# A change to a kernel

A Trainium2 kernel in raw Bass. Each change is traced through the code before it is run; then its result is given, and at the end why.

## The inputs

The reference program's inputs, by name, type and shape:

~~~text
x: float32 [32, 64, 256]
ctx_512: float32 [32, 64, 64]
L0_attn_conv_w: float32 [256, 1, 4]
L0_attn_conv_b: float32 [256]
L0_attn_x_proj_w: float32 [160, 256]
L0_attn_dt_proj_w: float32 [256, 128]
L0_attn_dt_proj_b: float32 [256]
L0_attn_A_log: float32 [256, 16]
L0_attn_D_param: float32 [256]
L0_xattn_Wq: float32 [2048, 256]
L0_xattn_w_kc_q: float32 [16, 128, 192]
L0_xattn_w_kc_kv: float32 [16, 128, 64]
L0_xattn_W_qr: float32 [16, 192, 64]
L0_xattn_W_kr: float32 [16, 64, 64]
L0_xattn_Wo: float32 [256, 2048]
L0_ffn_gate_w: float32 [8, 256]
L0_ffn_w1: float32 [8, 256, 176]
L0_ffn_w2: float32 [8, 176, 256]
L0_ffn_w3: float32 [8, 256, 176]
L0_ffn_sw1: float32 [256, 176]
L0_ffn_sw2: float32 [176, 256]
L0_ffn_sw3: float32 [256, 176]
~~~

## The kernel

This version passes the check below. Parts that the changes do not touch are left out, as marked.

~~~python
import numpy as np
import concourse.bass as bass
import concourse.mybir as mybir
from contextlib import ExitStack
P = 128
D = 256
KD = D // P
T_ALL, SEQ = 2048, 64
GT = 512
NG = T_ALL // GT
TT = GT // P
NB = GT // SEQ
NBP = NB // 2
NS, RANK, TAPS = 16, 128, 4
H, DC, DQ, R = 16, 64, 192, 64
HP = H // 2
QT = 2 * DQ // P
E, HID = 8, 176
MT = -(-((E + 1) * HID) // P)
# ... lines 20 to 29 stand in the diff
SPLIT_N = 4
UNIT_N = 4
TAIL_YT, TAIL_X1, TAIL_N = 2, 4, 4
# ... lines 33 to 36 left out
FFN_N = 2
def before(g, per, s, depth):
    return g * per + max(0, s + 1 - depth)
CREDIT = {"sync": {"out_done": 16},
          "tensor": dict.fromkeys(["pe_hu", "pe_ctx", "pe_sc", "pe_w2", "pe_qp", "pe_at", "pe_comb", "pe_y",
                                   "pe_qb"], 1),
          "scalar": dict.fromkeys(["act_g", "act_hq", "act_b"], 1),
          "gpsimd": dict.fromkeys(["pool_at", "pool_act", "pool_hc", "kv"], 1),
          "vector": dict.fromkeys(["x2_ready", "ffn", "unit", "tail"], 1)}
CREDIT_OF = {name: c for names in CREDIT.values() for name, c in names.items()}
class Sems(dict):
    def at(self, name, n):
        return self[name], n + CREDIT_OF.get(name, 0)
class Steps:
    def __init__(self, eng, s, name, per):
        self.eng, self.s, self.name, self.per, self.k, self.base = eng, s, name, per, 0, 0
    def start(self, round_):
        assert self.k in (0, self.per), (self.k, self.per)
        self.base, self.k = round_ * self.per, 0
        return self
    def mark(self, instruction):
        self.k += 1
        instruction.then_inc(self.s[self.name], 1)
    def at(self, k):
        return self.s.at(self.name, self.base + k)
    def link(self, instruction):
        self.mark(instruction)
        self.eng.wait_ge(*self.at(self.k))
def build(nc, a, out):
# ... lines 66 to 68 left out
    with ctx:
        def sb(name, shape, dt=f32):
            return ctx.enter_context(nc.sbuf_tensor(name, shape, dt))
        def sem(name):
            return ctx.enter_context(nc.semaphore(name))
        ident = sb("ident", [P, P])
        sel_bc = sb("sel_bc", [96, 2 * NS, P], bf16)
# ... lines 76 to 87 left out
        minus_half = sb("minus_half", [P, TT])
        wf = sb("wf", [P, KD, H * DQ])
        n_mat = sb("n_mat", [P, HP, 2, 4, DC])
        u_mat = sb("u_mat", [P, HP, D])
# ... lines 92 to 95 left out
        x2 = sb("x2", [P, TT, D])
        ln_stats = [sb(f"ln_stats{k}", [P, TT, 6]) for k in range(3)]
        ln_mv = [sb(f"ln_mv{k}", [P, TT, 2]) for k in range(3)]
        ln_s = [sb(f"ln_s{k}", [P, 3, TT]) for k in range(3)]
# ... lines 100 to 105 left out
        h = sb("h", [P, KD, GT])
        hc = sb("hc", [P, 2, KD, GT])
        b_sb = sb("b_sb", [P, 2, GT])
        c_sb = sb("c_sb", [P, 2, GT])
        bc_parts = sb("bc_parts", [96, GT], bf16)
        xn1 = h[:, :, :].rearrange("p k t -> p (k t)").rearrange("p (t d) -> p t d", t=TT)
# ... lines 112 to 114 left out
        bc_hi = sb("bc_hi", [96, GT], bf16)
# ... lines 116 to 121 left out
        xn2 = h[:, :, :].rearrange("p k t -> p (k t)").rearrange("p (t d) -> p t d", t=TT)
        hq = sb("hq", [P, KD, GT])
        kr = sb("kr", [P, NB, DC])
        kr_t = sb("kr_t", [P, NB, DC])
        bd = sb("bd", [P, NB, P])
        kb = sb("kb", [P, NB, P])
        region = sb("region", [P, 9728])
        at = [0]
        def part(n, start=None):
            if start is not None:
                at[0] = start
            s = region[:, at[0]:at[0] + n]
# ... lines 134 to 136 left out
        wq_in = part(H * D, 0).rearrange("p (h d) -> p h d", h=H)
        wkq_in = part(H * DQ).rearrange("p (h d) -> p h d", h=H)
        wo_in = part(H * D, 0).rearrange("p (h d) -> p h d", h=H)
        wkv_in = part(H * DC).rearrange("p (h d) -> p h d", h=H)
        wkr_in = part(H * DC).rearrange("p (h d) -> p h d", h=H)
        wqr_in = part(H * DQ).rearrange("p (h d) -> p h d", h=H)
        prod = part(QT * 2 * GT, 0).rearrange("p (t c n) -> p t c n", t=QT, c=2)
        ctx_t = part(HP * GT).rearrange("p (h n) -> p h n", h=HP)
        qp = part(GT)
        sh = part(GT).rearrange("p (g l) -> p g l", l=SEQ)
        ex = part(GT).rearrange("p (g l) -> p g l", l=SEQ)
        at_t = part(GT).rearrange("p (b s) -> p b s", b=NBP)
        sm_s = sb("sm_s", [P, 3, NB])
# ... lines 150 to 156 stand in the diff
        g_bf = sb("g_bf", [P, 2, TT, E], bf16)
        comb = sb("comb", [P, TT, 96])
        comb_t = sb("comb_t", [96, GT], bf16)
        bank = [ctx.enter_context(nc.psum_tensor(f"bank{i}", [P, GT], f32)) for i in range(8)]
# ... lines 161 to 166 stand in the diff
            pe_z act_z softplus act_e act_ln pe_bc act_c act_b act_da unit pool_hc pe_y
            tail pe_yt pe_x2t act_hq
            kv pe_kv act_kb pe_qb prod_done pe_qp act_qp pe_sc softmax act_ex pool_at pe_at act_at pe_ctx
            act_ctx pe_wo x2_ready pe_x3t act_x3t pe_logit act_ge gate pe_comb act_comb pe_hu pe_g act_tf
            ffn act_g pool_act pe_w2 pe_prep1 pe_prep2 pe_prep3 prep1_out prep2_out prep3_out""".split()
        s = Sems((n, sem(n)) for n in names)
        block = ctx.enter_context(nc.Block())
        LN_SEM = [("ln1", "pow1"), ("ln2", "pow2"), ("ln3", "pow3")]
        @block.sync
        def _(sp):
# ... lines 177 to 180 left out
            def load_x(g):
                sp.wait_ge(*s.at("tail", g * TAIL_N))
                load("ld_x", x_raw[:, :, :], a["x"][bass.ds(g * GT, GT), :].rearrange("(n p) d -> p n d", p=P))
            def load_ctx(g):
                sp.wait_ge(*s.at("kv", g * KV_N))
                src = a["ctx"][bass.ds(g * GT, GT), :].rearrange("(b l) d -> l b d", l=SEQ)
                for dup in range(2):
                    load("ld_c", kr[dup * SEQ:(dup + 1) * SEQ, :, :], src)
            def stream_w13(g):
                for m in range(MT):
                    sp.wait_ge(*s.at("pe_hu", before(g, MT, m, RING)))
# ... lines 192 to 200 left out
            load("ld_mix", sel_bc[:, :, :], a["sel_bc"])
# ... lines 202 to 207 left out
            load("ld_prep1", wq_in, a["wq"])
            load("ld_prep1", wkq_in, a["wkq"])
            load("ld_w2", w2[:, :, :], a["w2"])
            sp.wait_ge(*s.at("pe_prep1", H))
            load("ld_prep2", wo_in, a["wo"])
            load("ld_prep2", wkv_in, a["wkv"])
            load("ld_prep2", wkr_in[0:R], a["wkr"])
            load("ld_prep2", wkr_in[R:2 * R], a["wkr"])
            load("ld_prep2", wqr_in, a["wqr"])
            def store(g):
                sp.wait_ge(*s.at("x2_ready", (g + 1) * 4))
                sp.dma_start(out[bass.ds(g * GT, GT), :].rearrange("(n p) d -> p n d", p=P),
                             x2[:, :, :]).then_inc(s["out_done"], 16)
# ... lines 221 to 229 left out
        def _(pool):
            for name, c in CREDIT["gpsimd"].items():
                pool.sem_inc(s[name], c)
            for k, (t, val) in enumerate([
                    (conv_in[:, :, :, 0:TAPS - 1], 0.0),
                    (minus_half[:, :], -0.5),
                    (bd[0:SEQ, :, SEQ:], 0.0), (bd[SEQ:, :, 0:SEQ], 0.0),
                    (da[:, :, :, 0:GT:SEQ], 0.0),
                    (n_mat[:, :, :, 1:3, :], 0.0),
                    (comb[:, :, :], 0.0)]):
                nc.gpsimd.memset(t, val).then_inc(s["mem_set"], 1)
                pool.wait_ge(*s.at("mem_set", k + 1))
            nc.gpsimd.memset(comb[:, :, E:E + 1], 0.5).then_inc(s["mem_set"], 1)
# ... lines 243 to 251 stand in the diff
                pool.wait_ge(*s.at("ld_c", (g + 1) * 32))
                pool.wait_ge(*s.at("pe_ctx", g * HP))
                cos = rope_k[:, 0:1, :].to_broadcast([P, NB, DC])
                for lo in (0, DC // 2):
                    hi = DC // 2 - lo
                    kv.mark(nc.gpsimd.tensor_tensor(
                        kr_t[:, :, lo:lo + DC // 2], kr[:, :, hi:hi + DC // 2],
                        rope_k[:, 1:2, lo:lo + DC // 2].to_broadcast([P, NB, DC // 2]), ALU.mult))
                pool.wait_ge(*kv.at(2))
                kv.link(nc.gpsimd.tensor_tensor(kr[:, :, :], kr[:, :, :], cos, ALU.mult))
                for rows, cols in ((slice(0, SEQ), slice(0, DC)), (slice(SEQ, P), slice(DC, P))):
                    kv.link(nc.gpsimd.tensor_tensor(bd[rows, :, cols], kr[rows], kr_t[rows], ALU.add))
            def unit(g, n):
                pool.wait_ge(*s.at("unit", (g * NS + n) * UNIT_N + 4))
                pool.wait_ge(*s.at("act_c", g * NS + n + 1))
                pool.wait_ge(*s.at("pe_y", before(g, NS, n, 2)))
                c = c_sb[:, n % 2:n % 2 + 1, :].to_broadcast([P, KD, GT])
                nc.gpsimd.tensor_tensor(hc[:, n % 2], h[:, :, :], c, ALU.mult).then_inc(s["pool_hc"], 1)
            def norm(g, p):
# ... lines 271 to 273 left out
                nc.gpsimd.tensor_tensor(sh, ex, inv, ALU.mult).then_inc(s["pool_at"], 1)
            def ffn_tile(g, m):
                n = g * MT + m
                pool.wait_ge(*s.at("ffn", (n + 1) * FFN_N))
                pool.wait_ge(*s.at("act_g", n + 1))
                nc.gpsimd.tensor_tensor(act_h[:, m, :], th_f[:, m % 2, :], gw[:, m % 2, :],
                                        ALU.mult).then_inc(s["pool_act"], 1)
# ... lines 281 to 283 left out
            for n in range(NS):
                unit(0, n)
            rstd(1, 0)
            def body(g, ahead):
                n = 0
                if ahead:
                    rstd(0, g + 1)
                for p in range(HP):
                    norm(g, p)
                    for _ in range(UNITS_AFTER_PAIR[p] if ahead else 0):
                        unit(g + 1, n)
                        n += 1
                rstd(2, g)
                for m in range(MT):
                    ffn_tile(g, m)
                    for _ in range(UNITS_AFTER_TILE[m] if ahead else 0):
                        unit(g + 1, n)
                        n += 1
                if ahead:
# ... lines 303 to 308 left out
        def _(act):
            for name, c in CREDIT["scalar"].items():
                act.sem_inc(s[name], c)
            def evict(dst, src, name):
                nc.scalar.activation(dst, src, ACT.Copy).then_inc(s[name], 1)
            act.wait_ge(*s.at("ld_mix", 7 * 16))
            nc.scalar.activation(a_neg[:, :, :], a_neg[:, :, :], ACT.Exp).then_inc(s["a_ready"], 1)
            def front_conv_in(g):
                act.wait_ge(*s.at("pe_x1t", g + 1))
                for k in range(KD):
                    evict(conv_in[:, k, :, TAPS - 1:], y_ps[k][:, :].rearrange("p (b t) -> p b t", b=NB),
# ... lines 320 to 323 left out
            def front_proj(g):
                act.wait_ge(*s.at("pe_proj", 2 * g + 1))
                evict(dt_raw, px[:, :], "act_dt_raw")
                act.wait_ge(*s.at("pe_proj", 2 * g + 2))
                evict(bc_hi[:, :], y_ps[0][0:96, :], "act_bc_hi")
                evict(bc_parts[0:32, :], y_ps[0][0:32, :], "act_bc_part")
# ... lines 330 to 333 left out
                                         bias=dt_b[:, k:k + 1]).then_inc(s["act_z"], 1)
            def front_log(g):
                act.wait_ge(*s.at("softplus", g * SP_N + SP_M))
# ... lines 337 to 343 stand in the diff
                for k in range(KD):
                    dst = da[:, n % 2, k, :].rearrange("p (b t) -> p b t", b=NB)[:, :, 1:]
                    src = dt_[:, k, :].rearrange("p (b t) -> p b t", b=NB)[:, :, 1:]
                    nc.scalar.activation(dst, src, ACT.Exp, scale=a_neg[:, k, n:n + 1]).then_inc(s["act_da"], 1)
                act.wait_ge(*s.at("pe_bc", (g * NS + n) * 2 + 1))
                act.wait_ge(*s.at("pool_hc", before(g, NS, n, 2)))
# ... lines 350 to 355 stand in the diff
                for k in range(KD):
                    evict(hq[:, k, :], y_ps[k][:, :], "act_hq")
# ... lines 358 to 364 stand in the diff
                act.wait_ge(*s.at("pe_qp", n + 1))
                act.wait_ge(*s.at("pe_sc", n))
                evict(qp, r2[:, :], "act_qp")
            def pair_at(g, p):
# ... lines 369 to 371 left out
                evict(at_t, r3[:, :].rearrange("p (b s) -> p b s", b=NBP), "act_at")
# ... lines 373 to 377 left out
            def pair_ctx(g, p):
# ... lines 379 to 382 left out
                evict(ctx_t[:, p, :], r3[:, :], "act_ctx")
            def ffn_tile(g, m):
                n = g * MT + m
                act.wait_ge(*s.at("pe_hu", n + 1))
                act.wait_ge(*s.at("pool_act", before(g, MT, m, 2)))
                nc.scalar.activation(th_f[:, m % 2, :], hu_ps[m % 2][0][:, :], ACT.Tanh,
                                     scale=0.5).then_inc(s["act_tf"], 1)
            def ffn_gate(g, m):
                n = g * MT + m
                act.wait_ge(*s.at("pe_g", n + 1))
                act.wait_ge(*s.at("pool_act", before(g, MT, m, 2)))
                evict(gw[:, m % 2, :], r3[:, :], "act_g")
            act.wait_ge(*s.at("a_ready", 1))
            nc.scalar.mul(a_neg[:, :, :], a_neg[:, :, :], -1.0).then_inc(s["a_ready"], 1)
            act.wait_ge(*s.at("a_ready", 2))
            front_conv_in(0)
            front_tanh(0)
# ... lines 400 to 428 stand in the diff
                        pair_at(g, p - 1)
                    if ahead and p == 0:
                        front_conv_in(g + 1)
                    pair_exp(g, p)
                    if ahead and p == 0:
                        front_tanh(g + 1)
                    if ahead and p == 1:
# ... lines 436 to 438 left out
                    if ahead and p == 1:
                        front_z(g + 1)
                        front_log(g + 1)
                    for _ in range(UNITS_AFTER_PAIR[p] if ahead else 0):
                        unit(g + 1, n)
# ... lines 444 to 452 stand in the diff
                for m in range(MT):
                    ffn_tile(g, m)
                    if m == 1:
                        act.wait_ge(*s.at("pe_comb", g + 1))
                        evict(comb_t[:, :], r3[0:96, :], "act_comb")
                    if m:
                        ffn_gate(g, m - 1)
                    for _ in range(UNITS_AFTER_TILE[m] if ahead else 0):
                        unit(g + 1, n)
                        n += 1
# ... lines 463 to 468 stand in the diff
        @block.vector
        def _(dve):
            for name, c in CREDIT["vector"].items():
                dve.sem_inc(s[name], c)
            V = nc.vector
            dve.wait_ge(*s.at("ld_mix", 7 * 16))
            V.tensor_scalar(conv_w[:, :, :], conv_w[:, :, :], 0.5, None, ALU.mult).then_inc(s["conv_scaled"], 1)
# ... lines 476 to 499 stand in the diff
                dve.wait_ge(*s.at("ld_x", (g + 1) * 16))
                layernorm(0, g, x_raw, xn1)
            conv = Steps(dve, s, "conv", CONV_N)
            def front_conv(g):
                conv.start(g)
                dve.wait_ge(*s.at("act_conv_in", (g + 1) * KD))
                for j in range(TAPS):
                    for k in range(KD):
                        o = acc[:, k, :].rearrange("p (b t) -> p b t", b=NB)
                        i_ = conv_in[:, k, :, j:j + SEQ]
                        if j:
                            dve.wait_ge(*conv.at(KD * (j - 1) + k + 1))
                            conv.mark(V.scalar_tensor_tensor(out=o, in0=i_, scalar=conv_w[:, k, j:j + 1], in1=o,
                                                             op0=ALU.mult, op1=ALU.add))
                        else:
                            conv.mark(V.tensor_scalar(o, i_, conv_w[:, k, 0:1], conv_b[:, k:k + 1],
                                                      ALU.mult, ALU.add))
                dve.wait_ge(*s.at("act_tanh", g + 1))
                V.scalar_tensor_tensor(out=xc[:, :, :], in0=th_c, scalar=1.0, in1=acc[:, :, :],
                                       op0=ALU.add, op1=ALU.mult).then_inc(s["xc_ready"], 1)
            split = Steps(dve, s, "bc_split", SPLIT_N)
            soft = Steps(dve, s, "softplus", SP_N)
            def front_split(g):
# ... lines 523 to 525 left out
                split.link(V.tensor_tensor(bc_r, y_ps[0][0:96, :], bc_hi[:, :], ALU.subtract))
                split.mark(V.tensor_copy(bc_parts[32:64, :], bc_r[32:64, :]))
                split.link(V.tensor_copy(bc_hi[64:96, :], bc_r[64:96, :]))
                split.mark(V.tensor_tensor(bc_parts[64:96, :], bc_r[64:96, :], bc_hi[64:96, :], ALU.subtract))
            def front_abs(g):
                soft.start(g)
                dve.wait_ge(*s.at("act_z", (g + 1) * KD))
                soft.mark(V.scalar_tensor_tensor(out=sp_e[:, :, :], in0=zs, scalar=-1.0, in1=zs,
                                                 op0=ALU.mult, op1=ALU.min))
            def front_dt(g):
                dve.wait_ge(*s.at("act_e", g + 1))
                soft.link(V.tensor_scalar(sp_c, sp_e[:, :, :], 1.0, -1.0, ALU.add, ALU.add))
                soft.link(V.tensor_tensor(sp_c, sp_e[:, :, :], sp_c, ALU.subtract))
                dve.wait_ge(*s.at("act_ln", g + 1))
                soft.link(V.tensor_tensor(sp_c, sp_ln[:, :, :], sp_c, ALU.add))
                e, series = sp_e[:, :, :], u[:, :, :]
                soft.link(V.tensor_scalar(series, e, -1 / 4, 1 / 3, ALU.mult, ALU.add))
                soft.link(V.tensor_tensor(series, series, e, ALU.mult))
# ... lines 544 to 554 left out
            steps = Steps(dve, s, "unit", UNIT_N)
            def unit(g, n):
                steps.start(g * NS + n)
                dve.wait_ge(*s.at("act_b", g * NS + n + 1))
                b = b_sb[:, n % 2:n % 2 + 1, :].to_broadcast([P, KD, GT])
                steps.mark(V.tensor_tensor(v[:, :, :], u[:, :, :], b, ALU.mult))
                dve.wait_ge(*s.at("act_da", (g * NS + n + 1) * KD))
                d3 = da[:, n % 2].rearrange("p k (b t) -> p (k b) t", b=NB)[:, :, 1:]
                steps.mark(V.tensor_scalar(d3, d3, LOG_FLOOR, None, ALU.max))
                dve.wait_ge(*steps.at(1))
                steps.mark(V.tensor_scalar(v[:, :, :], v[:, :, :], LOG_FLOOR, None, ALU.max))
                dve.wait_ge(*steps.at(3))
                dve.wait_ge(*s.at("pool_hc", before(g, NS, n, 1)))
                steps.link(V.tensor_tensor_scan(h[:, :, :].rearrange("p k t -> p (k t)"),
                                                da[:, n % 2].rearrange("p k t -> p (k t)"),
                                                v[:, :, :].rearrange("p k t -> p (k t)"),
                                                0.0, ALU.mult, ALU.add))
            tail_s = Steps(dve, s, "tail", TAIL_N)
            def tail(g):
                tail_s.start(g)
                dve.wait_ge(*s.at("pe_y", (g + 1) * NS))
# ... lines 576 to 584 left out
            def products(g, p):
# ... lines 586 to 589 left out
                for t in range(QT):
                    dve.wait_ge(*s.at("pe_qb", n * QT + t + 1))
                    for c in range(2):
                        tab = rope_q[:, c, t, :].unsqueeze(1).to_broadcast([P, NB, SEQ])
                        V.tensor_tensor(prod[:, t, c, :].rearrange("p (b s) -> p b s", b=NB),
                                        q_ps[t][:, :].rearrange("p (b s) -> p b s", b=NB), tab,
                                        ALU.mult).then_inc(s["prod_done"], 1)
# ... lines 597 to 613 left out
            def route(g):
# ... lines 615 to 618 left out
                step, tt = gate.link, V.tensor_tensor
# ... lines 620 to 640 left out
                step(tt(gt[6][:, :, :], gt[3][:, :, :], gt[4][:, :, :], ALU.add))
                step(V.tensor_copy(g_bf[:, 0], gt[6][:, :, :]))
                step(tt(gt[1][:, :, :], gt[6][:, :, :], g_bf[:, 0], ALU.subtract))
                dve.wait_ge(*s.at("pe_comb", g))
                gate_hi = V.tensor_copy(comb[:, :, 0:E], g_bf[:, 0])
                gate.mark(gate_hi)
                gate.link(V.tensor_copy(g_bf[:, 1], gt[1][:, :, :]))
                return tt
            def route_parts(g):
                gate.mark(V.tensor_copy(comb[:, :, 32:32 + E], g_bf[:, 1]))
                gate.mark(V.tensor_tensor(comb[:, :, 64:64 + E], gt[1][:, :, :], g_bf[:, 1], ALU.subtract))
            f = Steps(dve, s, "ffn", FFN_N)
            def ffn_tile(g, m):
                f.start(g * MT + m)
                dve.wait_ge(*s.at("act_tf", g * MT + m + 1))
                hb, ub = hu_ps[m % 2]
                th = th_f[:, m % 2, :]
                f.link(V.scalar_tensor_tensor(out=th, in0=th, scalar=1.0, in1=hb[:, :], op0=ALU.add, op1=ALU.mult))
                f.mark(V.tensor_tensor(th, th, ub[:, :], ALU.mult))
# ... lines 660 to 664 left out
            for n in range(NS):
                unit(0, n)
            tail(0)
            def body(g, ahead):
                n = 0
                products(g, 0)
                if ahead:
                    front_ln(g + 1)
                for p in range(HP):
# ... lines 674 to 676 left out
                    if ahead and p == 2:
                        front_dt(g + 1)
                    softmax_sum(g, p)
                    if ahead and p == 0:
                        front_conv(g + 1)
                    if ahead and p == 1:
                        front_split(g + 1)
                        front_abs(g + 1)
# ... lines 685 to 698 stand in the diff
                    ffn_tile(g, m)
                    for _ in range(UNITS_AFTER_TILE[m] if ahead else 0):
                        unit(g + 1, n)
                        n += 1
# ... lines 703 to 709 stand in the diff
                body(i, True)
            body(NG - 1, False)
        @block.tensor
        def _(pe):
            for name, c in CREDIT["tensor"].items():
                pe.sem_inc(s[name], c)
            mm = nc.tensor.matmul
            def group(b, pairs, name=None):
                for i_, (l, r) in enumerate(pairs):
# ... lines 719 to 732 stand in the diff
                pe.wait_ge(*s.at("xc_ready", g + 1))
                pe.wait_ge(*s.at("act_conv_in", (g + 1) * KD))
                pe.wait_ge(*s.at("act_b", g * NS))
                group(px[:, :], [(xp_dt[:, k, :], xc[:, k, :]) for k in range(KD)], "pe_proj")
                group(y_ps[0][0:96, :], [(xp_bc[:, k, :], xc[:, k, :]) for k in range(KD)], "pe_proj")
            def front_z(g):
                pe.wait_ge(*s.at("act_dt_raw", g + 1))
                pe.wait_ge(*s.at("act_bc_part", g + 1))
                pe.wait_ge(*s.at("bc_split", g * SPLIT_N + 1))
                for k in range(KD):
                    group(y_ps[k][:, :], [(dtw[:, k * P:(k + 1) * P], dt_raw)], "pe_z" if k == KD - 1 else None)
            def y_sum(g, n):
                pe.wait_ge(*s.at("pool_hc", g * NS + n + 1))
                if n == 0:
                    pe.wait_ge(*s.at("act_z", (g + 1) * KD))
                for k in range(KD):
# ... lines 749 to 763 stand in the diff
                    for k in range(KD):
                        at_ = (t % 2) * D + k * P
                        last = nc.tensor.transpose(y_ps[t // 2][:, at_:at_ + P], yt[:, k, t * P:(t + 1) * P],
# ... lines 767 to 789 stand in the diff
                    group(q_ps[t][:, :], [(wf[:, k, c:c + P], hq[:, k, :]) for k in range(KD)], "pe_qb")
            def latent_query(g, p):
                n = g * HP + p
# ... lines 793 to 795 left out
                else:
                    pe.wait_ge(*s.at("act_kb", (g + 1) * 2))
                todo = [(t, c) for t in range(2) for c in range(2)]
                for i_, (t, c) in enumerate(todo):
                    for hd in range(2):
                        blk, tile = (t, t) if hd == 0 else (2 + t, 1 + t)
                        last = mm(r2[hd * DC:(hd + 1) * DC, :], n_mat[:, p, c, blk, :], prod[:, tile, c, :],
                                  start=i_ == 0, stop=i_ == len(todo) - 1)
                last.then_inc(s["pe_qp"], 1)
            def scores(g, p):
                n = g * HP + p
                pe.wait_ge(*s.at("act_qp", n + 1))
                if p == 0:
                    pe.wait_ge(*s.at("act_kb", (g + 1) * 2))
                for bp in range(NBP):
                    for o in range(2):
                        b = 2 * bp + o
                        last = mm(r2[o * SEQ:(o + 1) * SEQ, bp * P:(bp + 1) * P], qp[:, b * SEQ:(b + 1) * SEQ],
                                  kb[:, b, :], start=bp == 0, stop=bp == NBP - 1, skip_group_check=True)
                last.then_inc(s["pe_sc"], 1)
            def weights_t(g, p):
# ... lines 817 to 821 left out
                for bp in range(NBP):
                    last = nc.tensor.transpose(r3[:, bp * P:(bp + 1) * P], w[:, bp, :], ident[:, :])
                last.then_inc(s["pe_at"], 1)
            def context(g, p):
                n = g * HP + p
                pe.wait_ge(*s.at("act_at", n + 1))
                for b in range(NB):
                    last = mm(r3[:, b * SEQ:(b + 1) * SEQ], bd[:, b, :],
# ... lines 830 to 841 stand in the diff
                    last.then_inc(s["pe_wo"], 1)
            def ffn_up(g, m):
                n = g * MT + m
                slot = m % RING
                pe.wait_ge(*s.at(f"ld_w13_{slot}", (g * len(range(slot, MT, RING)) + m // RING + 1) * 16))
                if m == 0:
                    pe.wait_ge(*s.at("act_x3t", (g + 1) * KD))
                if m >= 2:
                    pe.wait_ge(*s.at("ffn", (n - 1) * FFN_N))
                for w, b in enumerate(hu_ps[m % 2]):
                    group(b[:, :], [(w13[:, m % RING, w, k, :], x3t[:, k, :]) for k in range(KD)],
                          "pe_hu" if w else None)
            def ffn_gate(g, m):
                n = g * MT + m
# ... lines 856 to 859 left out
                group(r3[:, :], [(sel_comb[:, m, :], comb_t[:, :])], "pe_g")
            def ffn_down(g, m):
                n = g * MT + m
                pe.wait_ge(*s.at("pool_act", n + 1))
# ... lines 864 to 870 stand in the diff
            pe.wait_ge(*s.at("ld_const", 96))
            pe.wait_ge(*s.at("ld_mix", 7 * 16))
# ... lines 873 to 889 stand in the diff
                    rows = slice(c * R, (c + 1) * R)
                    wqr = wqr_in[rows, 2 * p:2 * p + 2, :].rearrange("p h q -> p (h q)")
                    for blk, (tile, hd) in enumerate(((0, 0), (1, 0), (1, 1), (2, 1))):
                        last = mm(bank[3 + 2 * c + p % 2][:, blk * DC:(blk + 1) * DC],
# ... lines 894 to 919 stand in the diff
                        weights_t(g, p - 1)
                    scores(g, p)
                    if ahead and p == 0:
                        front_x1t(g + 1)
                    if ahead and p == 1:
# ... lines 925 to 929 left out
                    if ahead and p == 1:
                        front_z(g + 1)
                    for _ in range(UNITS_AFTER_PAIR[p] if ahead else 0):
# ... lines 933 to 944 stand in the diff
                        last = mm(r3[:, t * E:(t + 1) * E], x3t[:, k, t * P:(t + 1) * P], gate_w[:, k, :],
                                  start=(t, k) == (0, 0), stop=(t, k) == (TT - 1, KD - 1), skip_group_check=True)
                last.then_inc(s["pe_logit"], 1)
                for m in range(MT):
                    ffn_up(g, m)
                    if m == 1:
                        pe.wait_ge(*s.at("gate", (g + 1) * GATE_N))
                        for t in range(TT):
                            last = nc.tensor.transpose(r3[0:96, t * P:(t + 1) * P], comb[:, t, :], ident[:, :])
                        last.then_inc(s["pe_comb"], 1)
                    if m:
                        ffn_gate(g, m - 1)
                    for _ in range(UNITS_AFTER_TILE[m] if ahead else 0):
# ... lines 958 to 971 stand in the diff
def rope_table(length, dim):
    inv = (1.0 / 10000.0 ** (np.arange(0, dim, 2, dtype=np.float32) / dim)).astype(np.float32)
    f = np.arange(length, dtype=np.float32)[:, None] * inv[None, :]
    return np.repeat(np.sin(f), 2, axis=-1), np.repeat(np.cos(f), 2, axis=-1)
def constants():
    sin_q, cos_q = rope_table(SEQ, DQ)
    sin_k, cos_k = rope_table(SEQ, DC)
# ... lines 979 to 982 left out
    sign = np.where(np.arange(DC) < DC // 2, -1.0, 1.0)
    rope_k = np.tile(np.stack([cos_k, sin_k * sign], axis=1), (2, 1, 1))
    sel_bc = np.zeros((96, 2 * NS, P))
    sel_comb = np.zeros((96, MT * P))
    for part in range(3):
        for r in range(2 * NS):
            sel_bc[32 * part + r, r, :] = 1
# ... lines 990 to 992 left out
    return {"ident": np.eye(P, dtype=f32), "rope_q": rope_q.astype(f32), "rope_k": rope_k.astype(f32),
            "sel_bc": sel_bc.astype(np.dtype("bfloat16")),
            "sel_comb": sel_comb.reshape(96, MT, P).astype(np.dtype("bfloat16")),
            "prio": np.tile(np.arange(E, 0, -1, dtype=f32), (P, 1))}
def laid_out(x, ctx_512, L0_attn_conv_w, L0_attn_conv_b, L0_attn_x_proj_w, L0_attn_dt_proj_w, L0_attn_dt_proj_b,
# ... lines 998 to 1005 left out
    pad = MT * P - (E + 1) * HID
    def packed(w, sw):
        cols = np.concatenate([n(w).transpose(1, 0, 2).reshape(D, E * HID), n(sw),
                               np.zeros((D, pad), np.float32)], axis=1)
        return cols.reshape(KD, P, MT, P).transpose(2, 1, 0, 3)
    w2 = np.concatenate([n(L0_ffn_w2).reshape(E * HID, D), n(L0_ffn_sw2), np.zeros((pad, D), np.float32)])
    qr = n(L0_xattn_W_qr).transpose(2, 0, 1)
    return {
        "x": n(x).reshape(T_ALL, D), "ctx": n(ctx_512).reshape(T_ALL, DC),
        "conv_w": halves(n(L0_attn_conv_w).reshape(D, TAPS)),
# ... lines 1016 to 1037 left out
~~~

## The check

Each version is built for the chip and then run in the instruction-level simulator with its race detector on. The run must end, and the outputs must be finite and agree with the reference within bounds. A version can fail by a data race, a semaphore race, a deadlock, NaN or inf, wrong values, a read of memory that it has not written, or a refusal by the build. The simulator fills memory that was never written with NaN and refuses most reads of bytes that still belong to an earlier tile.

## Change 1, to the kernel above

~~~diff
--- before.py
+++ after.py
@@ -20,10 +20,14 @@
 RING = 3
 LOG_FLOOR = 1e-38
 EPS = 1e-5
-UNITS_AFTER_PAIR = [0, 0, 1, 1, 1, 1, 2, 2]
+UNITS_AFTER_PAIR = [0, 0, 0, 1, 1, 2, 2, 2]
 UNITS_AFTER_TILE = [1, 0, 1, 0, 1, 0, 1, 1, 0, 1, 0, 1, 1]
 assert sum(UNITS_AFTER_PAIR) + sum(UNITS_AFTER_TILE) == NS
-LN_VAR, LN_OUT = 10, 18
+LN_PARTS = (1, 1, 2)
+def ln_var(k):
+    return 2 * TT // LN_PARTS[k] + 2
+def ln_out(k):
+    return 3 * TT // LN_PARTS[k] + 6
 CONV_N = KD * TAPS
 SP_M, SP_DT, SP_N = 1, 12, 13
 SMALL = 1 / 64
@@ -150,7 +154,7 @@
         act_h = part(MT * GT, 0).rearrange("p (m n) -> p m n", m=MT)
         x3t = part(KD * GT).rearrange("p (k n) -> p k n", k=KD)
         th_f = part(2 * GT).rearrange("p (k n) -> p k n", k=2)
-        xn3 = region[:, 11 * GT:13 * GT].rearrange("p (t d) -> p t d", t=TT)
+        xn3 = region[:, 0:TT * D].rearrange("p (t d) -> p t d", t=TT)
         gw = part(2 * GT).rearrange("p (k n) -> p k n", k=2)
         gt = [sb(f"gt{k}", [P, TT, E]) for k in range(7)]
         g_s = sb("g_s", [P, 8, TT])
@@ -161,6 +165,7 @@
         px, y_ps = bank[0], [bank[1], bank[2]]
         q_ps, r2, r3 = [bank[3], bank[4], bank[5]], bank[6], bank[7]
         hu_ps = [(bank[3], bank[4]), (bank[5], bank[6])]
+        x3_ps = w2_ps = hu_ps[1]
         names = """ld_const ld_mix ld_prep1 ld_prep2 ld_w2 ld_x ld_c ld_w13_0 ld_w13_1 ld_w13_2 out_done
             mem_set a_ready conv_scaled ln1 ln2 ln3 pow1 pow2 pow3
             pe_x1t act_conv_in conv act_tanh xc_ready pe_proj act_dt_raw act_bc_hi act_bc_part bc_split
@@ -243,9 +248,11 @@
             pool.wait_ge(*s.at("mem_set", 8))
             def rstd(k, g):
                 dve_sem, pool_sem = LN_SEM[k]
-                pool.wait_ge(*s.at(dve_sem, g * LN_OUT + LN_VAR))
-                nc.gpsimd.tensor_tensor(ln_s[k][:, 1, :], ln_s[k][:, 0, :], minus_half[:, :],
-                                        ALU.pow).then_inc(s[pool_sem], 1)
+                for part_ in range(LN_PARTS[k]):
+                    ts = slice(part_ * TT // LN_PARTS[k], (part_ + 1) * TT // LN_PARTS[k])
+                    pool.wait_ge(*s.at(dve_sem, (g * LN_PARTS[k] + part_) * ln_out(k) + ln_var(k)))
+                    nc.gpsimd.tensor_tensor(ln_s[k][:, 1, ts], ln_s[k][:, 0, ts], minus_half[:, ts],
+                                            ALU.pow).then_inc(s[pool_sem], 1)
             kv = Steps(pool, s, "kv", KV_N)
             def rope_keys(g):
                 kv.start(g)
@@ -337,7 +344,7 @@
                 nc.scalar.activation(sp_e[:, :, :], sp_e[:, :, :], ACT.Exp).then_inc(s["act_e"], 1)
                 act.wait_ge(*s.at("act_e", g + 1))
                 nc.scalar.activation(sp_ln[:, :, :], sp_e[:, :, :], ACT.Ln, bias=1.0).then_inc(s["act_ln"], 1)
-            def unit(g, n):
+            def fetch(g, n):
                 act.wait_ge(*s.at("unit", before(g, NS, n, 2) * UNIT_N))
                 if n == 0:
                     act.wait_ge(*s.at("softplus", g * SP_N + SP_DT))
@@ -350,6 +357,11 @@
                 evict(c_sb[:, n % 2, :], px[:, :], "act_c")
                 act.wait_ge(*s.at("pe_bc", (g * NS + n) * 2 + 2))
                 evict(b_sb[:, n % 2, :], px[:, :], "act_b")
+            def unit(g, n):
+                if n == 0:
+                    fetch(g, 0)
+                if n + 1 < NS:
+                    fetch(g, n + 1)
             def tail_hq(g):
                 act.wait_ge(*s.at("pe_x2t", g + 1))
                 act.wait_ge(*s.at("pe_qb", g * HP * QT))
@@ -358,7 +370,7 @@
             def keys(g):
                 act.wait_ge(*s.at("pe_kv", g + 1))
                 act.wait_ge(*s.at("pe_sc", g * HP))
-                for k, b in enumerate((r2, r3)):
+                for k, b in enumerate((q_ps[1], r3)):
                     evict(kb[:, 4 * k:4 * k + 4, :], b[:, :].rearrange("p (b c) -> p b c", c=P), "act_kb")
             def pair_qp(g, p):
                 n = g * HP + p
@@ -400,29 +412,31 @@
             front_proj(0)
             front_z(0)
             front_log(0)
-            for hd in range(H):
+            def fold_query(hd):
                 act.wait_ge(*s.at("pe_prep1", hd + 1))
                 for k in range(KD):
                     evict(wf[:, k, hd * DQ:(hd + 1) * DQ], bank[3 + hd % 2][:, k * DQ:(k + 1) * DQ], "prep1_out")
-            for p in range(HP):
+            def fold_pair(p):
                 act.wait_ge(*s.at("pe_prep2", p + 1))
-                if p == 0:
-                    act.wait_ge(*s.at("mem_set", 8))
                 for c in range(2):
                     src = bank[3 + 2 * c + p % 2][:, 0:4 * DC].rearrange("p (b d) -> p b d", b=4)
                     evict(n_mat[:, p, c, 0:4:3, :], src[:, 0:4:3, :], "prep2_out")
                     for b, rows in ((1, slice(0, SEQ)), (2, slice(SEQ, P))):
                         evict(n_mat[rows, p, c, b, :], src[rows, b, :], "prep2_out")
-            for p in range(HP):
                 act.wait_ge(*s.at("pe_prep3", p + 1))
-                evict(u_mat[:, p, :], bank[5 + p % 2][:, 0:D], "prep3_out")
+                evict(u_mat[:, p, :], bank[7][:, 0:D], "prep3_out")
             act.wait_ge(*s.at("mem_set", 8))
             for n in range(NS):
+                if n < NS // 4:
+                    for hd in range(4 * n, 4 * n + 4):
+                        fold_query(hd)
+                if n >= NS // 2:
+                    fold_pair(n - NS // 2)
                 unit(0, n)
             tail_hq(0)
+            keys(0)
             def body(g, ahead):
                 n = 0
-                keys(g)
                 for p in range(HP):
                     pair_qp(g, p)
                     if p:
@@ -444,9 +458,9 @@
                         n += 1
                 pair_at(g, HP - 1)
                 pair_ctx(g, HP - 1)
-                act.wait_ge(*s.at("pe_x3t", g + 1))
+                act.wait_ge(*s.at("pe_x3t", 2 * g + 2))
                 for k in range(KD):
-                    evict(x3t[:, k, :], q_ps[k][:, :], "act_x3t")
+                    evict(x3t[:, k, :], x3_ps[k][:, :], "act_x3t")
                 act.wait_ge(*s.at("pe_logit", g + 1))
                 nc.scalar.activation(gt[0][:, :, :], r3[:, 0:TT * E].rearrange("p (t e) -> p t e", e=E),
                                      ACT.Exp, scale=-1.0).then_inc(s["act_ge"], 1)
@@ -463,6 +477,7 @@
                 ffn_gate(g, MT - 1)
                 if ahead:
                     tail_hq(g + 1)
+                    keys(g + 1)
             with act.Fori(0, NG - 1) as i:
                 body(i, True)
             body(NG - 1, False)
@@ -476,24 +491,27 @@
             V.tensor_scalar(conv_b, conv_b, 0.5, None, ALU.mult).then_inc(s["conv_scaled"], 1)
             dve.wait_ge(*s.at("conv_scaled", 2))
             dve.wait_ge(*s.at("mem_set", 8))
-            ln = [Steps(dve, s, LN_SEM[k][0], LN_OUT) for k in range(3)]
-            def layernorm(k, g, x, xn):
+            ln = [Steps(dve, s, LN_SEM[k][0], ln_out(k)) for k in range(3)]
+            def layernorm(k, g, x, xn, part_=0):
                 st, mv, w = ln_stats[k], ln_mv[k], ln_s[k]
-                step = ln[k].start(g)
-                for t in range(TT):
+                n = g * LN_PARTS[k] + part_
+                tiles = range(part_ * TT // LN_PARTS[k], (part_ + 1) * TT // LN_PARTS[k])
+                ts = slice(tiles[0], tiles[-1] + 1)
+                step = ln[k].start(n)
+                for t in tiles:
                     step.mark(V.bn_stats(st[:, t, :], x[:, t, :]))
-                dve.wait_ge(*step.at(TT))
-                step.mark(V.memset(w[:, 2, :], 0.0))
-                for t in range(TT):
+                dve.wait_ge(*step.at(len(tiles)))
+                step.mark(V.memset(w[:, 2, ts], 0.0))
+                for t in tiles:
                     step.mark(V.bn_aggr(mv[:, t, :], st[:, t, :]))
-                dve.wait_ge(*step.at(2 * TT + 1))
-                step.mark(V.tensor_scalar(w[:, 0, :], mv[:, :, 1], EPS, None, ALU.add))
-                dve.wait_ge(*s.at(LN_SEM[k][1], g + 1))
-                step.link(V.tensor_tensor(w[:, 2, :], w[:, 1, :], w[:, 1, :], ALU.mult))
-                step.link(V.tensor_tensor(w[:, 2, :], w[:, 2, :], w[:, 0, :], ALU.mult))
-                step.link(V.tensor_scalar(w[:, 2, :], w[:, 2, :], -0.5, 1.5, ALU.mult, ALU.add))
-                step.link(V.tensor_tensor(w[:, 1, :], w[:, 2, :], w[:, 1, :], ALU.mult))
-                for t in range(TT):
+                dve.wait_ge(*step.at(2 * len(tiles) + 1))
+                step.mark(V.tensor_scalar(w[:, 0, ts], mv[:, ts, 1], EPS, None, ALU.add))
+                dve.wait_ge(*s.at(LN_SEM[k][1], n + 1))
+                step.link(V.tensor_tensor(w[:, 2, ts], w[:, 1, ts], w[:, 1, ts], ALU.mult))
+                step.link(V.tensor_tensor(w[:, 2, ts], w[:, 2, ts], w[:, 0, ts], ALU.mult))
+                step.link(V.tensor_scalar(w[:, 2, ts], w[:, 2, ts], -0.5, 1.5, ALU.mult, ALU.add))
+                step.link(V.tensor_tensor(w[:, 1, ts], w[:, 2, ts], w[:, 1, ts], ALU.mult))
+                for t in tiles:
                     step.mark(V.tensor_scalar(xn[:, t, :], x[:, t, :], mv[:, t, 0:1], w[:, 1, t:t + 1],
                                               ALU.subtract, ALU.mult))
             def front_ln(g):
@@ -685,14 +703,14 @@
                     for _ in range(UNITS_AFTER_PAIR[p] if ahead else 0):
                         unit(g + 1, n)
                         n += 1
-                dve.wait_ge(*s.at("pe_wo", g + 1))
                 dve.wait_ge(*s.at("out_done", g * 16))
                 for j in range(2):
+                    dve.wait_ge(*s.at("pe_wo", 2 * g + j + 1))
                     V.tensor_tensor(x2[:, 2 * j:2 * j + 2, :], x1[:, 2 * j:2 * j + 2, :],
                                     q_ps[j][:, :].rearrange("p (t d) -> p t d", t=2),
                                     ALU.add).then_inc(s["x2_ready"], 1)
-                dve.wait_ge(*s.at("x2_ready", g * 4 + 2))
-                layernorm(2, g, x2, xn3)
+                    dve.wait_ge(*s.at("x2_ready", g * 4 + j + 1))
+                    layernorm(2, g, x2, xn3, j)
                 route(g)
                 route_parts(g)
                 for m in range(MT):
@@ -703,7 +721,7 @@
                 if ahead:
                     tail(g + 1)
                 dve.wait_ge(*s.at("pe_w2", g + 1))
-                for j, b in enumerate((q_ps[2], r2)):
+                for j, b in enumerate(w2_ps):
                     V.tensor_tensor(x2[:, 2 * j:2 * j + 2, :], x2[:, 2 * j:2 * j + 2, :],
                                     b[:, :].rearrange("p (t d) -> p t d", t=2), ALU.add).then_inc(s["x2_ready"], 1)
             with dve.Fori(0, NG - 1) as i:
@@ -719,14 +737,14 @@
                     last = mm(b, l, r, start=i_ == 0, stop=i_ == len(pairs) - 1)
                 if name:
                     last.then_inc(s[name], 1)
-            def to_channels(xn, banks, name):
+            def to_channels(xn, banks, name, tiles=range(TT)):
                 for k in range(KD):
-                    for t in range(TT):
+                    for t in tiles:
                         last = nc.tensor.transpose(banks[k][:, t * P:(t + 1) * P], xn[:, t, k * P:(k + 1) * P],
                                                    ident[:, :])
                 last.then_inc(s[name], 1)
             def front_x1t(g):
-                pe.wait_ge(*s.at("ln1", (g + 1) * LN_OUT))
+                pe.wait_ge(*s.at("ln1", (g + 1) * ln_out(0)))
                 pe.wait_ge(*s.at("act_hq", g * KD))
                 to_channels(xn1, y_ps, "pe_x1t")
             def front_proj(g):
@@ -749,15 +767,18 @@
                     last = mm(y_ps[k][:, :], ident[:, :], hc[:, n % 2, k, :], start=n == 0, stop=n == NS - 1)
                 last.then_inc(s["pe_y"], 1)
             def unit(g, n):
-                if n == 0:
-                    pe.wait_ge(*s.at("bc_split", (g + 1) * SPLIT_N))
-                    pe.wait_ge(*s.at("act_dt_raw", g + 1))
-                pe.wait_ge(*s.at("act_b", before(g, NS, n, 1)))
-                group(px[:, :], [(sel_bc[:, NS + n, :], bc_parts[:, :])], "pe_bc")
-                if n:
-                    y_sum(g, n - 1)
-                pe.wait_ge(*s.at("act_c", g * NS + n + 1))
-                group(px[:, :], [(sel_bc[:, n, :], bc_parts[:, :])], "pe_bc")
+                for ahead in ((0, 1) if n == 0 else (n + 1,)):
+                    if ahead == 0:
+                        pe.wait_ge(*s.at("bc_split", (g + 1) * SPLIT_N))
+                        pe.wait_ge(*s.at("act_dt_raw", g + 1))
+                    if ahead < NS:
+                        pe.wait_ge(*s.at("act_b", g * NS + ahead))
+                        group(px[:, :], [(sel_bc[:, NS + ahead, :], bc_parts[:, :])], "pe_bc")
+                    if ahead >= 3:
+                        y_sum(g, ahead - 3)
+                    if ahead < NS:
+                        pe.wait_ge(*s.at("act_c", g * NS + ahead + 1))
+                        group(px[:, :], [(sel_bc[:, ahead, :], bc_parts[:, :])], "pe_bc")
             def tail_yt(g):
                 pe.wait_ge(*s.at("tail", g * TAIL_N + TAIL_YT))
                 for t in range(TT):
@@ -767,23 +788,25 @@
                                                    ident[:, :])
                 last.then_inc(s["pe_yt"], 1)
             def tail_x2t(g):
-                pe.wait_ge(*s.at("ln2", (g + 1) * LN_OUT))
+                pe.wait_ge(*s.at("ln2", (g + 1) * ln_out(1)))
                 to_channels(xn2, y_ps, "pe_x2t")
             def keys(g):
                 pe.wait_ge(*s.at("kv", (g + 1) * KV_N))
-                pe.wait_ge(*s.at("x2_ready", g * 4))
+                pe.wait_ge(*s.at("ffn", g * MT * FFN_N))
                 pe.wait_ge(*s.at("act_g", g * MT))
                 for b in range(NB):
-                    last = nc.tensor.transpose((r2, r3)[b // 4][:, (b % 4) * P:(b % 4 + 1) * P], bd[:, b, :],
+                    last = nc.tensor.transpose((q_ps[1], r3)[b // 4][:, (b % 4) * P:(b % 4 + 1) * P], bd[:, b, :],
                                                ident[:, :])
                 last.then_inc(s["pe_kv"], 1)
             def query(g, p):
                 n = g * HP + p
                 if p == 0:
                     pe.wait_ge(*s.at("act_hq", (g + 1) * KD))
-                    pe.wait_ge(*s.at("x2_ready", g * 4))
-                    pe.wait_ge(*s.at("ffn", g * MT * FFN_N))
                 for t in range(QT):
+                    if p == 0 and t == 1:
+                        pe.wait_ge(*s.at("act_kb", 2 * g + 1))
+                    if p == 0 and t == 2:
+                        pe.wait_ge(*s.at("x2_ready", g * 4))
                     if p:
                         pe.wait_ge(*s.at("prod_done", (n - 1) * PROD_N + 2 * t + 2))
                     c = (p * QT + t) * P
@@ -830,12 +853,12 @@
                               at_t[:, b // 2, (b % 2) * SEQ:(b % 2 + 1) * SEQ],
                               start=b == 0, stop=b == NB - 1, skip_group_check=True)
                 last.then_inc(s["pe_ctx"], 1)
-            def project(g, p):
+            def project(g, p, j):
                 pe.wait_ge(*s.at("act_ctx", g * HP + p + 1))
                 if p == 0:
                     pe.wait_ge(*s.at("prod_done", (g + 1) * HP * PROD_N))
-                for t in range(TT):
-                    last = mm(q_ps[t // 2][:, (t % 2) * D:(t % 2 + 1) * D], ctx_t[:, p, t * P:(t + 1) * P],
+                for t in (2 * j, 2 * j + 1):
+                    last = mm(q_ps[j][:, (t % 2) * D:(t % 2 + 1) * D], ctx_t[:, p, t * P:(t + 1) * P],
                               u_mat[:, p, :], start=p == 0 and t % 2 == 0, stop=p == HP - 1,
                               skip_group_check=True)
                 if p == HP - 1:
@@ -864,7 +887,7 @@
                 if m == 0:
                     pe.wait_ge(*s.at("ffn", (g + 1) * MT * FFN_N))
                 for t in range(TT):
-                    last = mm((q_ps[2], r2)[t // 2][:, (t % 2) * D:(t % 2 + 1) * D], act_h[:, m, t * P:(t + 1) * P],
+                    last = mm(w2_ps[t // 2][:, (t % 2) * D:(t % 2 + 1) * D], act_h[:, m, t * P:(t + 1) * P],
                               w2[:, m, :], start=m == 0 and t % 2 == 0, stop=m == MT - 1, skip_group_check=True)
                 if m == MT - 1:
                     last.then_inc(s["pe_w2"], 1)
@@ -873,17 +896,15 @@
             front_x1t(0)
             front_proj(0)
             front_z(0)
-            pe.wait_ge(*s.at("ld_prep1", 32))
-            for hd in range(H):
+            def fold_query(hd):
                 if hd >= 2:
                     pe.wait_ge(*s.at("prep1_out", (hd - 1) * KD))
                 for k in range(KD):
                     last = mm(bank[3 + hd % 2][:, k * DQ:(k + 1) * DQ], wq_in[:, hd, k * P:(k + 1) * P],
                               wkq_in[:, hd, :], start=k == 0, stop=k == KD - 1, skip_group_check=True)
                 last.then_inc(s["pe_prep1"], 1)
-            pe.wait_ge(*s.at("ld_prep2", 5 * 16))
-            pe.wait_ge(*s.at("prep1_out", H * KD))
-            for p in range(HP):
+            def fold_pair(p):
+                pe.wait_ge(*s.at("prep1_out", H * KD))
                 if p >= 2:
                     pe.wait_ge(*s.at("prep2_out", (p - 1) * 6))
                 for c in range(2):
@@ -894,26 +915,33 @@
                                   wqr[:, tile * P:(tile + 1) * P], wkr_in[rows, 2 * p + hd, :],
                                   start=blk == 0, stop=blk == 3, skip_group_check=True)
                 last.then_inc(s["pe_prep2"], 1)
-            pe.wait_ge(*s.at("prep2_out", HP * 6))
-            for p in range(HP):
-                if p >= 2:
-                    pe.wait_ge(*s.at("prep3_out", p - 1))
+                if p >= 1:
+                    pe.wait_ge(*s.at("prep3_out", p))
                 for hd in range(2):
-                    last = mm(bank[5 + p % 2][hd * DC:(hd + 1) * DC, 0:D], wkv_in[:, 2 * p + hd, :],
+                    last = mm(bank[7][hd * DC:(hd + 1) * DC, 0:D], wkv_in[:, 2 * p + hd, :],
                               wo_in[:, 2 * p + hd, :], start=True, stop=True)
                 last.then_inc(s["pe_prep3"], 1)
+            pe.wait_ge(*s.at("ld_prep1", 32))
             for n in range(NS):
+                if n < NS // 4:
+                    for hd in range(4 * n, 4 * n + 4):
+                        fold_query(hd)
+                if n == NS // 2:
+                    pe.wait_ge(*s.at("ld_prep2", 5 * 16))
+                if n >= NS // 2:
+                    fold_pair(n - NS // 2)
                 unit(0, n)
-            y_sum(0, NS - 1)
+            for n in (NS - 2, NS - 1):
+                y_sum(0, n)
             tail_yt(0)
             tail_x2t(0)
             pe.wait_ge(*s.at("prep2_out", HP * 6))
             pe.wait_ge(*s.at("prep3_out", HP))
             pe.wait_ge(*s.at("ld_w2", 16))
+            keys(0)
             def body(g, ahead):
                 n = 0
                 query(g, 0)
-                keys(g)
                 for p in range(HP):
                     latent_query(g, p)
                     if p:
@@ -933,12 +961,15 @@
                         unit(g + 1, n)
                         n += 1
                 for p in range(HP - 1):
-                    project(g, p)
+                    project(g, p, 0)
                 weights_t(g, HP - 1)
                 context(g, HP - 1)
-                project(g, HP - 1)
-                pe.wait_ge(*s.at("ln3", (g + 1) * LN_OUT))
-                to_channels(xn3, q_ps, "pe_x3t")
+                project(g, HP - 1, 0)
+                for p in range(HP):
+                    project(g, p, 1)
+                for j in range(2):
+                    pe.wait_ge(*s.at("ln3", (g * 2 + j + 1) * ln_out(2)))
+                    to_channels(xn3, x3_ps, "pe_x3t", (2 * j, 2 * j + 1))
                 pe.wait_ge(*s.at("act_x3t", (g + 1) * KD))
                 for t in range(TT):
                     for k in range(KD):
@@ -958,14 +989,16 @@
                         unit(g + 1, n)
                         n += 1
                 ffn_gate(g, MT - 1)
-                if ahead:
-                    y_sum(g + 1, NS - 1)
                 for m in range(MT):
                     ffn_down(g, m)
-                    if ahead and m == 3:
+                    if ahead and m in (0, 2):
+                        y_sum(g + 1, NS - 2 + m // 2)
+                    if ahead and m == 5:
                         tail_yt(g + 1)
-                    if ahead and m == 9:
+                    if ahead and m == 11:
                         tail_x2t(g + 1)
+                if ahead:
+                    keys(g + 1)
             with pe.Fori(0, NG - 1) as i:
                 body(i, True)
             body(NG - 1, False)
~~~

### Trace

1. The diff in order:
   - `UNITS_AFTER_PAIR` becomes [0,0,0,1,1,2,2,2].
   - `LN_VAR`/`LN_OUT` become functions with `LN_PARTS = (1, 1, 2)`.
   - `xn3` moves to region columns 0 to 1023.
   - `x3_ps` and `w2_ps` both name banks 5 and 6.
   - Pool `rstd` loops over parts.
   - ACT `unit` becomes `fetch`, one unit ahead.
   - `keys` moves to banks 4 and 7, and to the end of the previous trip.
   - Weight folding interleaves with the first units; prep3 uses bank 7.
   - ACT reads `x3t` from `x3_ps` after `pe_x3t` 2g+2.
   - DVE layernorm takes tile ranges; the x2 sum runs in halves on `pe_wo` 2g+j+1.
   - PE `unit` runs ahead with `y_sum` lagging; `query` waits change; `project` is split by j; `y_sum`, `tail_yt`, `tail_x2t` and `keys` shift around `ffn_down`.

2. Unit counts: pairs give 1+1+2+2+2 = 8, tiles 8, total 16 = NS. The assert holds. The first unit now follows pair 3, after `front_dt` at p == 2.

3. Layernorm counts. For k=0: 4 stats + 1 memset + 4 aggr + 1 add = 10 = 8+2; then 4 links + 4 outputs = 18 = 12+6. For k=2: 2+1+2+1 = 6 = `ln_var(2)`; +4+2 = 12 = `ln_out(2)`. The wait `step.at(2 * len(tiles) + 1)` is 5, which is 2+1+2. Pool waits `(g*2+part_)*12+6` and increments `pow3` twice per g; DVE waits n+1 with n = 2g+part. For g=0: 6 and 18, `pow3` 1 and 2; PE waits 12 and 24. All agree, and the slices 0:2 and 2:4 are disjoint.

4. Does `xn3` at columns 0 to 1023 overwrite live bytes? It covers `prod[0]` (columns 0 to 1023) and act_h tiles 0 and 1. The last prod readers are `latent_query` matmuls, ahead of `project` on PE. The Trainium skill's TensorE page states that matmuls start and complete in program order, so `pe_wo` 2g+1 orders them before the DVE writes. The old place, columns 5632 to 6655, was ctx_t pairs 5 and 6, still read by the j=1 projections; the new place avoids them, since ctx_t starts at 3072. Pool writes act_h[0] only after `ffn`, hence after `pe_hu`, hence after the transposes. The next `products` follows DVE's `pe_w2` wait. No overlap stays open.

5. Split `project`: `pe_wo` fires at p=7 of each j, 2 per g. For j=1, t=2 starts bank 4 at p=0 and t=3 lands on cleared bits in disjoint columns. DVE reads bank 3 while PE writes bank 4, so no bank is shared. `out_done` is still waited before both x2 writes.

6. Banks 5 and 6 for x3: bank 5's product readers are closed by `prod_done (g+1)*HP*PROD_N` in project p=0. Bank 6's scores are consumed before pair 7's weights reach `weights_t` on PE. ACT waits for both `pe_x3t` increments. `ffn_up` m=1 reuses 5 and 6 after `act_x3t`; m=0 uses 3 and 4, which DVE finished before `ln3` reached its full count. `ffn_down` m=0 waits for all `ffn`, and its banks are the ones already used before.

7. `keys(g)` writes banks 4 and 7. Bank 4 was hu_ps[0][1], read last by DVE at m=12: closed by `ffn` at g*26. Bank 7: closed by `act_g` at g*13. bd comes from `kv` (g+1)*KV_N. Its call site in pool's body is left out; `rope_keys(g+1)` needs only `ld_c` and `pe_ctx`, so the earlier PE wait adds no visible cycle. kb is protected by ACT's `pe_sc` g*HP. On the first trip, the `prep2_out` 48 and `prep3_out` 8 waits precede `keys(0)`.

8. `query` loses its `ffn` and `x2_ready` waits at the top. t=0 writes bank 3, closed by the `ffn` wait in `keys`, earlier on PE. t=1 writes bank 4 after `act_kb` 2g+1, the first evict, which is the bank 4 one. t=2 writes bank 5 after `x2_ready` g*4; that wait also covers bank 6 for `latent_query`. Bank 7 is covered by `act_kb` (g+1)*2 in `latent_query` p=0. Nothing is uncovered.

9. `fetch` buffers. fetch(n) waits `unit` for g*16+max(0,n-1) units: da and b_sb slot n%2 were last used by unit n-2. c_sb uses the same number on `pool_hc`. For fetch(g,0) and fetch(g,1) the value is g*16, the whole previous group. PE for `ahead` waits `act_b` g*16+ahead before overwriting px, and `act_c` before the second group. Unit 15 has ahead 16 and only sums.

10. `y_sum` indices: unit 2 sums 0, unit 15 sums 13, the tail sums 14 and 15, giving 16 `pe_y`. Pool unit n needs n-1 sums, the last being y_sum(n-2), issued in PE unit n. For n=15 that is y_sum(13), which needs only pool unit 13. No cycle.

11. Could the look-ahead close a cycle across queues? At tile 7 (unit 12), ACT fetch(13) waits for pool unit 11 at tile 6, behind pool's `ffn_tile(6)`, which needs `act_g` for tile 6. ACT evicts that in `ffn_gate(6)` at tile 7, before its units, and PE issues that gate before its unit 12. Closed. At pair 5, units 2 and 3: fetch(4) waits for DVE and pool unit 2, behind `softmax_sum(5)` and `norm(5)`; both need `pair_exp(5)`, already issued on ACT. The old y_sum at pair 6 also made PE wait on a same-pair pool unit. Lines 674 to 676 and 933 onward are left out; nothing printed closes a loop.

12. Folding: heads 0 to 15 go in units 0 to 3, pairs 0 to 7 in units 8 to 15. `prep2_out` is 6 per pair and `(p-1)*6` fits the two alternating banks. Bank 7 waits `prep3_out` p. ACT order matches PE order. The removed `mem_set` wait in the pair fold is covered by `act.wait_ge(*s.at("mem_set", 8))` before the unit loop. The second loads wait for `pe_prep1` 16, reached in unit 3, well before unit 8.

13. Shift after `ffn_down`: y_sum 14 and 15 at m = 0 and 2, before `tail_yt` at 5 and `tail_x2t` at 11; DVE's tail precedes its `pe_w2` wait, so its order agrees with PE's. `store` depends on `x2_ready`, not on keys.

14. The riskiest new access is the layernorm half writing `xn3` over prod while PE still projects; `pe_wo` 2g+1 and the disjoint ctx_t columns close it. No count, bank or wait is found wrong. The remaining doubt is in left-out lines. The forecast is a pass.

Verdict before the run: it passes the check (chance of passing: 86 in 100).

### Result

The version passed the check.

## Why change 1 passed

A near version failed with a data race:

~~~text
RaceCondition: Single-core race (core 0)
WRITE(region) without proper synchronization with prior op READ(region) which is PE instruction #557, but this WRITE is only synchronized with PE instructions through #546.
Prior Instruction I-4624 :  PE Matmult wait:S[act_ctx]>=R[PE_tmp_4350] out=[dt.float32@bank4_set:[[512, 128], [1, 256]]] in=[dt.float32@u_mat_set+1280:[[2048, 128], [1, 256]], dt.float32@region_set+5888:[[9728, 128], [1, 128]]] start_tensor_calc=False stop_tensor_calc=False tile_size=(128, 128) tile_position=(0, 0) 
[cut]
~~~

From that version to this one:

~~~diff
--- before.py
+++ after.py
@@ -155,5 +155,5 @@
         x3t = part(KD * GT).rearrange("p (k n) -> p k n", k=KD)
         th_f = part(2 * GT).rearrange("p (k n) -> p k n", k=2)
-        xn3 = region[:, 11 * GT:13 * GT].rearrange("p (t d) -> p t d", t=TT)
+        xn3 = region[:, 0:TT * D].rearrange("p (t d) -> p t d", t=TT)
         gw = part(2 * GT).rearrange("p (k n) -> p k n", k=2)
         gt = [sb(f"gt{k}", [P, TT, E]) for k in range(7)]
~~~

The easiest place to break is the DVE's first-half `layernorm(2, g, x2, xn3, j)`, which now runs while PE is still in the j = 1 `project` loop. DVE waits only for `pe_wo` 2g+1, which marks the end of j = 0, so ctx_t is still being read.

In the code, ctx_t takes columns 3072 to 7167 of `region`. The near version's `xn3` took 5632 to 6655, that is, pairs 5 and 6. The message's reader writes bank4, takes `u_mat_set+1280` (pair 5 of 256 columns each) and `region_set+5888`, pair 5 from token 256: the j = 1, t = 2 matmul. With two matmuls per pair, #557 is eleven after #546, where the j = 0 loop likely ends. The write's own line is cut; likely it is the first-half `xn3` output, whose columns 5632 to 6143 hold 5888.

The line `xn3 = region[:, 0:TT * D]` moves the output to columns 0 to 1023, which are `prod[:, 0]`. Its PE readers are in `latent_query`, issued before `project`. The Trainium skill's TensorE page says that matmuls complete in program order, so `pe_wo` 2g+1 covers them. The deciding rule, from the message, is that a write must be synchronized with the prior read of the same bytes.

The trace in hindsight. The forecast was right. Step 4 decided it: it put the old place on ctx_t pairs 5 and 6, "still read by the j=1 projections", and the near version's message shows a pair 5 read. It closed the new place by the `latent_query` order and `pe_wo` 2g+1. Step 11 errs in one detail: it says that lines 933 onward are left out, but lines 933 to 944 and 958 to 971 stand in the diff and the lines between are printed. Steps 7 and 11 rested partly on left-out lines: the call site of `rope_keys`, and lines 674 to 676 in the DVE's pair loop. The pass settles both doubts for the simulator: no deadlock or race was reported there. Nothing was run on a chip.

To carry over. When a wait is split so that a consumer starts after half of a producer loop, check whether the consumer's output buffer shares bytes with inputs that the second half still reads.
